# A change to a kernel

A Trainium2 kernel in raw Bass. Each change is traced through the code before it is run; then its result is given, and at the end why.

## The inputs

The reference program's inputs, by name, type and shape:

~~~text
x: float32 [32, 56, 128]
ctx_1024: float32 [32, 1500, 128]
mask_BxSxS2_if1: int32 [32, 56, 1500]
g_xattn: float32 [2]
g_ffn: float32 [2]
L0_xattn_qw: float32 [128, 128]
L0_xattn_qb: float32 [128]
L0_xattn_kw: float32 [128, 128]
L0_xattn_kb: float32 [128]
L0_xattn_vw: float32 [128, 128]
L0_xattn_vb: float32 [128]
L0_xattn_ow: float32 [128, 128]
L0_xattn_ob: float32 [128]
L0_ffn_w_ln1: float32 [128]
L0_ffn_Wq: float32 [128, 1024]
L0_ffn_Wkva: float32 [128, 48]
L0_ffn_Wkvb: float32 [16, 512]
L0_ffn_Wo: float32 [1024, 128]
L0_ffn_w_ln2: float32 [128]
L0_ffn_Wgate: float32 [128, 8]
L0_ffn_expert_bias: float32 [8]
L0_ffn_Wg: float32 [8, 128, 64]
L0_ffn_Wu: float32 [8, 128, 64]
L0_ffn_Wd: float32 [8, 64, 128]
L0_ffn_sWg: float32 [1, 128, 64]
L0_ffn_sWu: float32 [1, 128, 64]
L0_ffn_sWd: float32 [1, 64, 128]
L1_xattn_Wq: float32 [128, 128]
L1_xattn_bq: float32 [128]
L1_xattn_Wk: float32 [128, 128]
L1_xattn_bk: float32 [128]
L1_xattn_Wv: float32 [128, 128]
L1_xattn_bv: float32 [128]
L1_xattn_Wo: float32 [128, 128]
L1_xattn_bo: float32 [128]
L1_ffn_Wr: float32 [128, 8]
L1_ffn_W1: float32 [8, 128, 512]
L1_ffn_b1: float32 [8, 512]
L1_ffn_W2: float32 [8, 512, 128]
L1_ffn_b2: float32 [8, 128]
~~~

## The kernel

This version passes the check below. Parts that the changes do not touch are left out, as marked.

~~~python
from contextlib import ExitStack
import numpy as np
import concourse.bass as bass
from concourse import mybir
F32 = mybir.dt.float32
I32 = mybir.dt.int32
U32 = mybir.dt.uint32
BF16 = mybir.dt.bfloat16
ALU = mybir.AluOpType
ACT = mybir.ActivationFunctionType
AX = mybir.AxisListType
C = 128
# ... lines 13 to 16 left out
PAIRS = H // 2
ROWS = 2 * T
# ... lines 19 to 23 left out
SB = 3
SW = KEYS // SB
# ... lines 26 to 41 left out
E = 8
I0 = 64
# ... lines 44 to 50 left out
    def sem(name):
        mine.append(nc.alloc_semaphore(ph + name))
        return mine[-1]
# ... lines 54 to 62 left out
def load_next(block, nxt):
    @block.sync
    def _(sp):
        for dst, src in nxt["loads"]:
            sp.dma_start(dst[tuple(slice(None) for _ in dst.shape)], src).then_inc(nxt["w_dma"], 16)
def norm_phase(nc, res, src_gate, want_rms, ph, nxt):
    XT, XN, UPD = res["XT"], res["XN"], res["UPD"]
    tokens = res["tokens"]
    W, N = chunks_of(tokens)
    with ExitStack() as ctx:
        sem = phase_semaphores(nc, ctx, ph)
        sb = lambda n, s: ctx.enter_context(nc.sbuf_tensor(ph + n, s, F32))
        assert N <= 4
        NT, PER = tokens // ROWS, W // ROWS
# ... lines 77 to 95 left out
        block = ctx.enter_context(nc.Block())
        load_next(block, nxt)
        def cols(n):
            return slice(n * W, n * W + W)
        @block.gpsimd
        def _(pool):
            pool.memset(ones[:, :], 1.0).then_inc(ones_ready, 1)
        @block.tensor
        def _(pe):
            def squares_mean(rnd):
                for n in range(N):
                    pe.wait_ge(sq_ready, rnd * N + n + 1)
                    for t in range(PER):
                        mm = pe.matmul(var_ps[0:ROWS, n * PER + t:n * PER + t + 1], sq[:, n, t * ROWS:(t + 1) * ROWS], res["avg"][:, 0:1], start=True, stop=True)
                mm.then_inc(var_done, 1)
            def widen(rnd):
                for n in range(N):
                    pe.wait_ge(diag_ready, rnd * N + n + 1)
                    pe.matmul(mean_ps[:, n, 0:W], ones[:, :], diag[:, n, :, :].rearrange("r t q -> r (t q)"), start=True, stop=True).then_inc(wide_done, 1)
            for n in range(N):
                if src_gate is not None:
                    pe.wait_ge(x_ready, n + 1)
                pe.matmul(mean_ps[:, n, 0:W], res["avg"][:, :], XT[:, cols(n)], start=True, stop=True).then_inc(mean_done, 1)
            squares_mean(0)
            pe.wait_ge(ones_ready, 1)
            widen(0)
            if want_rms is not None:
                squares_mean(1)
                widen(1)
        @block.scalar
        def _(act):
            for n in range(N):
                act.wait_ge(dev_ready, n + 1)
                act.activation(sq[:, n, :], dev[:, n, :], ACT.Square).then_inc(sq_ready, 1)
            act.wait_ge(var_done, 1)
            act.activation(sd[:, :], var_ps[0:ROWS, 0:NT], ACT.Sqrt, bias=res["eps"][0:ROWS, 0:1]).then_inc(sd_ready, 1)
            if want_rms is not None:
                for n in range(N):
                    act.wait_ge(xn_ready, n + 1)
                    act.activation(sq[:, n, :], XN[:, cols(n)], ACT.Square).then_inc(sq_ready, 1)
                act.wait_ge(var_done, 2)
                act.activation(sd[:, :], var_ps[0:ROWS, 0:NT], ACT.Sqrt, bias=res["eps"][0:ROWS, 0:1]).then_inc(sd_ready, 1)
        @block.vector
        def _(dve):
# ... lines 140 to 144 left out
                    dve.tensor_tensor(diag[:, n, :, :], res["ident"][0:ROWS, 0:ROWS].unsqueeze(1).to_broadcast([ROWS, PER, ROWS]),
                                      sd[:, n * PER:(n + 1) * PER].unsqueeze(2).to_broadcast([ROWS, PER, ROWS]), ALU.mult).then_inc(diag_ready, 1)
# ... lines 147 to 164 left out
def load_phase(nc, res, ins, ph):
    with ExitStack() as ctx:
        sem = phase_semaphores(nc, ctx, ph)
# ... lines 168 to 170 left out
        block = ctx.enter_context(nc.Block())
# ... lines 172 to 174 left out
        def _(sp):
            for dst, src in todo:
                sp.dma_start(dst[:, :], src).then_inc(loaded, 16)
            sp.dma_start(qsel32[:, :, :], ins["qsel"]).then_inc(loaded, 16)
            sp.dma_start(res["gather"][:, :, :, :], ins["gather"]).then_inc(loaded, 16)
            sp.wait_ge(loaded, 16 * (len(todo) + 2))
        @block.vector
        def _(dve):
            dve.memset(res["avg"][:, :], 1.0 / C).then_inc(made, 1)
            dve.memset(res["eps"][:, :], EPS).then_inc(made, 1)
            dve.wait_ge(loaded, 16 * (len(todo) + 2))
            dve.tensor_copy(res["qsel"][:, :, :], qsel32[:, :, :]).then_inc(made, 1)
            dve.tensor_copy(res["identb"][:, :], res["ident"][:, :]).then_inc(made, 1)
        @block.scalar
        def _(act):
            act.wait_ge(loaded, 16 * (len(todo) + 2))
            act.activation(res["gates"][:, :], res["gates"][:, :], ACT.Tanh).then_inc(made, 1)
# ... lines 192 to 194 left out
def xattn_phase(nc, res, w, now, mask, ph):
    XN, UPD, B = res["XN"], res["UPD"], res["B"]
    tokens = res["tokens"]
    masked = mask is not None
    W, N = chunks_of(tokens)
    HALF = PAIRS // 2
    THIRDS = PAIRS * SB
    with ExitStack() as ctx:
        sem = phase_semaphores(nc, ctx, ph)
        sb = lambda n, s, d=F32: ctx.enter_context(nc.sbuf_tensor(ph + n, s, d))
        pb = lambda n, s: ctx.enter_context(nc.psum_tensor(ph + n, s, F32))
# ... lines 206 to 256 left out
        krest_ready = sem("krest_ready")
# ... lines 258 to 270 left out
        mT_ready = sem("mT_ready")
# ... lines 272 to 281 left out
        out_taken = sem("out_taken")
# ... lines 283 to 292 left out
        block = ctx.enter_context(nc.Block())
# ... lines 294 to 315 left out
        def _(sp):
# ... lines 317 to 342 left out
            sp.wait_ge(k2_ready, SB)
# ... lines 344 to 348 left out
            def batch(i, s, first, last):
                b = 2 * i + s
                final_pair = isinstance(i, int) and i == B // 2 - 1
                if not last:
                    sp.wait_ge(k2_ready, SB * (b + 2))
# ... lines 354 to 364 left out
        def _(pool):
# ... lines 366 to 374 left out
            def split_keys(b, s):
                for u in range(SB):
                    cols = slice(u * SW, (u + 1) * SW)
                    pool.wait_ge(krest_ready, SB * b + u + 1)
                    pool.tensor_tensor(kpart[:, s, 1, cols], krest[:, u, :], zero[:, 0:1].to_broadcast([C, SW]), ALU.add).then_inc(k1_ready, 1)
                    pool.wait_ge(k1_ready, SB * b + u + 1)
                    pool.tensor_tensor(kpart[:, s, 2, cols], krest[:, u, :], kpart[:, s, 1, cols], ALU.subtract).then_inc(k2_ready, 1)
            def make_mask(i, s, early_one):
# ... lines 383 to 386 left out
                pool.tensor_scalar(maskb[:, s, :].bitcast(F32), maskb[:, s, :], 0.0, MASKED, ALU.is_equal, ALU.mult).then_inc(mask_ready, 1)
            def make_pen0(b):
# ... lines 389 to 392 left out
                pool.tensor_scalar(pen0[:, :, :], maskT[:, :, :], 0.0, MASKED, ALU.is_equal, ALU.mult).then_inc(pen0_ready, 1)
            def make_pen(b, s, free):
# ... lines 395 to 397 left out
                pool.tensor_tensor(pen[:, s, :, :], pen0[:, :, :], live[:, :].unsqueeze(1).to_broadcast([C, KCH, T]), ALU.mult).then_inc(pen_ready, 1)
# ... lines 399 to 417 left out
        def _(pe):
            def keys(s, u):
                pe.matmul(m0_ps[:, 0:SW], wk[:, :], ctxT[:, s, u * SW:(u + 1) * SW], start=True, stop=True).then_inc(k_done, 1)
            def values(s, u):
                for jj in range(VJ):
                    j = u * VJ + jj
                    m = keys_of(j)
                    mm = pe.matmul(m1_ps[0:m, jj * C:(jj + 1) * C], ctxT[:, s, j * KC:j * KC + m], wv[:, :], start=True, stop=True)
                mm.then_inc(v_done, 1)
            def sum_penalties(b):
                pe.wait_ge(pen0_ready, b + 1)
                for j in range(KCH):
                    mm = pe.matmul(m0_ps[:, 0:T], ones[:, 0:C], pen0[:, j, :], start=(j == 0), stop=(j == KCH - 1))
                mm.then_inc(live_done, 1)
            def place_queries(b):
# ... lines 433 to 436 left out
                for p in range(PAIRS):
                    x = qlive[:, p // 2, :] if masked else qstack[:, p // 2, b * T:(b + 1) * T]
                    mm = pe.matmul(m1_ps[:, p * T:(p + 1) * T], res["qsel"][:, p % 2, :], x, start=True, stop=True)
                mm.then_inc(qpack_done, 1)
            def turn_maxima(b, g):
                bank = (m0_ps, m1_ps)[g]
                pe.wait_ge(mpart_ready, 2 * b + g + 1)
                for tt in range(HALF):
                    for r in (0, QW):
                        mm = pe.matmul(bank[r:r + 2, tt * T:(tt + 1) * T], mpart[:, g * HALF + tt, :], res["identb"][:, r:r + T], start=True, stop=True)
                mm.then_inc(mT_done, 1)
            def row_scores(i, s, t, k, first):
                b = 2 * i + s
                m = THIRDS * b + SB * t + k
                if t == 0 and k == 0:
                    pe.wait_ge(qpack_ready, 2 * b + 2)
                if b == 1 and t == 0 and k == 0:
                    pe.wait_ge(ones_dma, 64)
                if t % HALF == 0 and k == 0:
                    pe.wait_ge(kpack_dma[s][t // HALF], 16 * SLOTS * (i + 1))
                if not (first and t == 0 and k < 2):
                    pe.wait_ge(s_taken, m - 1)
                pe.matmul(row_ps[:, (SB * t + k) % 2, 0:SW], qpack[:, s, t, :, :].rearrange("x h q -> x (h q)"),
                          kpack[:, s, t, k * SW:(k + 1) * SW], start=True, stop=True).then_inc(s_done, 1)
            def key_scores(b, s, t, banks, first):
                n = PAIRS * b + t
                if t % HALF == 0 and banks[0] == 0:
                    pe.wait_ge(mT_ready, 4 * b + 2 * (t // HALF) + 2)
                    if masked and t == 0:
# ... lines 466 to 468 left out
                for k in banks:
                    whole = [j for j in range(k * TB, (k + 1) * TB) if keys_of(j) == KC]
                    for group in ([j for j in range(k * TB, (k + 1) * TB) if keys_of(j) < KC], whole):
# ... lines 472 to 474 left out
                        if masked:
                            pe.matmul(sT_ps[0:m, k, c0:c0 + len(group) * ROWS].rearrange("x (j h q) -> x j h q", h=2, q=T), res["identb"][:, 0:m],
                                      pen[:, s, j0:j0 + len(group), :].unsqueeze(2).to_broadcast([C, len(group), 2, T]), start=True, stop=False)
                        for j in group:
                            c = (j - k * TB) * ROWS
                            mm = pe.matmul(sT_ps[0:m, k, c:c + ROWS].rearrange("x (h q) -> x h q", q=T), kpack[:, s, t, j * KC:j * KC + m], qpack[:, s, t, :, 0:T],
                                           start=not masked, stop=(not masked or j == group[-1]))
                mm.then_inc(t_done, 1)
            def weigh(b, s, t, first):
                n = PAIRS * b + t
                pe.wait_ge(p_ready, 2 * n + 2)
                if t == 0:
                    pe.wait_ge(v_ready, SB * (b + 1))
                    if not first:
                        pe.wait_ge(pv_taken, 2 * b)
                if t == HALF:
                    pe.wait_ge(pv_taken, 2 * b + 1)
                for j in range(KCH):
                    g = j % 4
                    m = keys_of(j)
                    mm = pe.matmul(pv_ps[32 * g:32 * g + 32, (t % HALF) * ROWS:(t % HALF + 1) * ROWS], vx[0:m, s, j, t, :], pT[0:m, t % 2, j * ROWS:(j + 1) * ROWS], start=(j < 4), stop=(j >= KCH - 4))
                mm.then_inc(pv_done, 1)
# ... lines 497 to 507 left out
            def batch(i, s, first, last):
                b = 2 * i + s
                for t in range(PAIRS):
                    row_scores(i, s, t, 0, first)
                    if t == 0 and not last:
                        if not first:
                            pe.wait_ge(ctx_dma[1 - s], 16 * (i + s))
                        if b:
                            pe.wait_ge(mT_ready, 4 * b - 2)
                        keys(1 - s, 0)
                    if t == 1 and not last:
                        pe.wait_ge(krest_ready, SB * (b + 1) + 1)
                        keys(1 - s, 1)
                    if t == 2 and not last:
                        pe.wait_ge(krest_ready, SB * (b + 1) + 2)
                        keys(1 - s, 2)
                    if t == 3:
                        pe.wait_ge(v_ready, SB * b + 1)
                        values(s, 1)
                    if t == 4:
                        pe.wait_ge(v_ready, SB * b + 2)
                        values(s, 2)
                    if t == 5 and not last:
                        pe.wait_ge(v_ready, SB * b + 3)
                        place_queries(b + 1)
                    if t >= 5:
                        key_scores(b, s, t - 5, (0, 1), first)
                    elif not first:
                        key_scores(b - 1, 1 - s, t + PAIRS - 5, (0, 1), False)
                    row_scores(i, s, t, 1, first)
                    if t >= 5:
                        key_scores(b, s, t - 5, (2,), first)
                    elif not first:
                        key_scores(b - 1, 1 - s, t + PAIRS - 5, (2,), False)
                    if t == 6 and not first:
                        if last:
                            pe.wait_ge(v_ready, SB * b + 3)
# ... lines 545 to 566 stand in the diff
                        elif masked:
                            pe.wait_ge(qlive_ready, b + 2)
# ... lines 569 to 574 stand in the diff
            for n in range(N):
                pe.matmul(query_bank(n), wq[:, :], XN[:, n * W:(n + 1) * W], start=True, stop=True).then_inc(q_done, 1)
            for u in range(SB):
                if u:
                    pe.wait_ge(krest_ready, u)
                keys(0, u)
            pe.wait_ge(q2_ready, N)
            pe.wait_ge(set_up, SETUPS)
            for bank in (sT_ps[:, 0, :], sT_ps[:, 1, :], sT_ps[:, 2, :], m1_ps[:, :]):
                pe.matmul(bank, qpack[:, 0, 0, :, :].rearrange("x h q -> x (h q)"), ones[:, 0:512], start=True, stop=True)
            pe.wait_ge(krest_ready, SB)
            if masked:
                sum_penalties(0)
            place_queries(0)
            pe.wait_ge(ones_dma, 32)
            every_batch(batch)
            b = B - 1
            for t in range(6):
                if t == 0:
                    pe.wait_ge(out_taken, b)
                    turn_maxima(b, 1)
                if t < 5:
                    key_scores(b, 1, t + PAIRS - 5, (0, 1), False)
                    key_scores(b, 1, t + PAIRS - 5, (2,), False)
                weigh(b, 1, t + PAIRS - 6, False)
            pe.wait_ge(mT_ready, 4 * b + 4)
            select(b)
            project(b)
        @block.scalar
        def _(act):
# ... lines 605 to 612 left out
            def take_keys(b, s, u, packed):
                act.wait_ge(k_done, SB * b + u + 1)
# ... lines 615 to 618 left out
            def load_context(b, s):
                act.wait_ge(v_done, SB * (b - 1))
                act.dma_start(ctxT[:, s, :], w["ctxT"][bass.ds(b, 1), :, :].rearrange("a c k -> (a c) k")).then_inc(ctx_dma[s], 16)
            def take_values(b, s, u):
                act.wait_ge(v_done, SB * b + u + 1)
                act.activation(vx[:, s, u * VJ:(u + 1) * VJ, :, 0:2 * DH], m1_ps[:, :].rearrange("k (j p d) -> k j p d", p=PAIRS, d=2 * DH), ACT.Copy).then_inc(v_ready, 1)
            def take_queries(b, s):
                act.wait_ge(qpack_done, b + 1)
                for hh in range(2):
                    r = slice(hh * QW, hh * QW + QW)
                    act.activation(qpack[r, s, :, hh, 0:T], m1_ps[r, 0:PAIRS * T].rearrange("x (p q) -> x p q", q=T), ACT.Copy).then_inc(qpack_ready, 1)
            def take_maxima(b, s, g):
                bank = (m0_ps, m1_ps)[g]
                act.wait_ge(mT_done, 2 * b + g + 1)
                for hh in range(2):
                    r = slice(hh * QW, hh * QW + 2)
                    act.activation(qpack[r, s, g * HALF:(g + 1) * HALF, hh, 0:T], bank[r, 0:HALF * T].rearrange("x (p q) -> x p q", q=T), ACT.Copy).then_inc(mT_ready, 1)
            def take_pv(b, half):
                act.wait_ge(pv_done, PAIRS * b + HALF * (half + 1))
                act.activation(pv_sb[:, half, :], pv_ps[:, 0:HALF * ROWS], ACT.Copy).then_inc(pv_taken, 1)
# ... lines 639 to 641 left out
            def take_out(b):
                act.wait_ge(out_done, b + 1)
                act.activation(UPD[:, bass.ds(b * T, T)], m1_ps[:, 0:T], ACT.Identity, bias=bias[:, 2:3]).then_inc(out_taken, 1)
            def batch(i, s, first, last):
                b = 2 * i + s
                for t in range(PAIRS):
                    if t < SB and not last:
# ... lines 649 to 651 left out
                    if t == 5 and not last:
# ... lines 653 to 655 left out
                    elif not first:
# ... lines 657 to 674 left out
            for n in range(N):
                cols = slice(n * W, (n + 1) * W)
                act.wait_ge(q32_ready, n + 1)
                act.activation(qpart[:, 0, cols], q32[:, cols], ACT.Copy).then_inc(q0_ready, 1)
            for u in range(SB):
                take_keys(0, 0, u, None)
            for n in range(N):
                cols = slice(n * W, (n + 1) * W)
                act.wait_ge(qrest_ready, n + 1)
                act.activation(qpart[:, 1, cols], q32[:, cols], ACT.Copy).then_inc(q1_ready, 1)
# ... lines 685 to 698 left out
        def _(dve):
            def take_scores(b, s, t, k):
# ... lines 701 to 704 left out
                if masked:
# ... lines 706 to 708 left out
                    dve.tensor_tensor_reduce(scratch[:, turn, :], bank, maskb[:, s, k * SW:(k + 1) * SW].bitcast(F32), 1.0, -3.0e38, ALU.add, ALU.max, mxp[:, t, k:k + 1]).then_inc(s_taken, 1)
                else:
                    dve.tensor_reduce(mxp[:, t, k:k + 1], bank, AX.X, ALU.max).then_inc(s_taken, 1)
            def split_maxima(b, g):
                cols = slice(g * HALF, (g + 1) * HALF)
                n = 2 * b + g + 1
                dve.wait_ge(s_taken, THIRDS * b + SB * HALF * (g + 1))
                if masked:
                    dve.tensor_reduce(nmax0[:, :], mxp[:, cols, :], AX.X, ALU.max, negate=True).then_inc(nmax0_ready, 1)
                    dve.wait_ge(nmax0_ready, n)
                    dve.scalar_tensor_tensor(nmax[:, :], nmax0[:, :], -MASKED / 2, nmax0[:, :], ALU.is_lt, ALU.mult).then_inc(nmax_step, 1)
                else:
                    dve.tensor_reduce(nmax[:, :], mxp[:, cols, :], AX.X, ALU.max, negate=True).then_inc(nmax_step, 1)
                dve.wait_ge(nmax_step, n)
                dve.tensor_copy(mpart[:, cols, 0], nmax[:, :]).then_inc(mcast_ready, 1)
                dve.wait_ge(mcast_ready, n)
                dve.tensor_tensor(mpart[:, cols, 1], nmax[:, :], mpart[:, cols, 0], ALU.subtract).then_inc(mpart_ready, 1)
            def rest_of_keys(b, s, u):
                dve.wait_ge(k0_ready, SB * b + u + 1)
                if not (isinstance(b, int) and b == 0):
                    dve.wait_ge(k2_ready, SB * (b - 1) + u + 1)
                dve.scalar_tensor_tensor(krest[:, u, :], m0_ps[:, 0:SW], bias[:, 1:2], kpart[:, s, 0, u * SW:(u + 1) * SW], ALU.add, ALU.subtract).then_inc(krest_ready, 1)
            def find_live(b):
# ... lines 732 to 735 left out
                dve.scalar_tensor_tensor(qlive[:, :, :], m0_ps[0:3 * PAIR_ROWS, 0:T].unsqueeze(1).to_broadcast([3 * PAIR_ROWS, GROUPS, T]), MASKED * (KEYS - 0.5), qstack[:, :, bass.ds(b * T, T)], ALU.is_gt, ALU.mult).then_inc(qlive_ready, 1)
            def normalise(b):
# ... lines 738 to 740 left out
                dve.tensor_tensor(o_nrm[:, :], m1_ps[:, 0:ROWS], rrec[:, :], ALU.mult).then_inc(onrm_ready, 1)
            def join_heads(b):
                dve.wait_ge(oTa_ready, b + 1)
                dve.scalar_tensor_tensor(oT[:, :], o_nrm[:, T:ROWS], res["headsel"][:, 1:2], oTa[:, :], ALU.mult, ALU.add).then_inc(oT_ready, 1)
            def batch(i, s, first, last):
                b = 2 * i + s
                for t in range(PAIRS):
                    for k in range(SB):
# ... lines 749 to 751 left out
                        if k == 1 and t < SB and not last:
# ... lines 753 to 757 left out
                    if t == 3 and masked and not last:
                        find_live(b + 1)
            dve.wait_ge(w_dma, W_ALL)
            for n in range(N):
                dve.wait_ge(q_done, n + 1)
                cols = slice(n * W, (n + 1) * W)
                dve.tensor_scalar(q32[:, cols], query_bank(n), bias[:, 0:1], float(DH) ** -0.5, ALU.add, ALU.mult).then_inc(q32_ready, 1)
            for n in range(N):
                cols = slice(n * W, (n + 1) * W)
                dve.wait_ge(q32_ready, n + 1)
                dve.wait_ge(q0_ready, n + 1)
                dve.tensor_tensor(q32[:, cols], q32[:, cols], qpart[:, 0, cols], ALU.subtract).then_inc(qrest_ready, 1)
            for u in range(SB):
                rest_of_keys(0, 0, u)
            for n in range(N):
                cols = slice(n * W, (n + 1) * W)
                dve.wait_ge(qrest_ready, n + 1)
                dve.wait_ge(q1_ready, n + 1)
                dve.tensor_tensor(qpart[:, 2, cols], q32[:, cols], qpart[:, 1, cols], ALU.subtract).then_inc(q2_ready, 1)
            if masked:
# ... lines 778 to 783 left out
def rms_phase(nc, res, src, dst, w, ph, nxt):
    W, N = chunks_of(res["tokens"])
    NT, PER = res["tokens"] // ROWS, W // ROWS
    with ExitStack() as ctx:
        sem = phase_semaphores(nc, ctx, ph)
        sb = lambda n, s: ctx.enter_context(nc.sbuf_tensor(ph + n, s, F32))
        sq = sb("sq", [C, N, W])
        ones = sb("ones", [ROWS, C])
        sd = sb("sd", [ROWS, NT])
        diag = sb("diag", [ROWS, N, PER, ROWS])
        ms_ps = ctx.enter_context(nc.psum_tensor(ph + "ms", [C, 512], F32))
        wide_ps = ctx.enter_context(nc.psum_tensor(ph + "wide", [C, N, 512], F32))
# ... lines 796 to 803 left out
        block = ctx.enter_context(nc.Block())
        load_next(block, nxt)
        @block.gpsimd
        def _(pool):
            pool.memset(ones[:, :], 1.0).then_inc(ones_ready, 1)
        @block.tensor
        def _(pe):
            for n in range(N):
                pe.wait_ge(sq_ready, n + 1)
                for t in range(PER):
                    mm = pe.matmul(ms_ps[0:ROWS, n * PER + t:n * PER + t + 1], sq[:, n, t * ROWS:(t + 1) * ROWS], res["avg"][:, 0:1], start=True, stop=True)
            mm.then_inc(ms_done, 1)
            pe.wait_ge(ones_ready, 1)
            for n in range(N):
                pe.wait_ge(diag_ready, n + 1)
                pe.matmul(wide_ps[:, n, 0:W], ones[:, :], diag[:, n, :, :].rearrange("r t q -> r (t q)"), start=True, stop=True).then_inc(wide_done, 1)
        @block.scalar
        def _(act):
            for n in range(N):
                act.activation(sq[:, n, :], src[:, n * W:(n + 1) * W], ACT.Square).then_inc(sq_ready, 1)
            act.wait_ge(ms_done, 1)
            act.activation(sd[:, :], ms_ps[0:ROWS, 0:NT], ACT.Sqrt, bias=res["eps"][0:ROWS, 0:1]).then_inc(sd_ready, 1)
        @block.vector
        def _(dve):
            dve.wait_ge(sd_ready, 1)
            dve.reciprocal(sd[:, :], sd[:, :]).then_inc(rrms_ready, 1)
            dve.wait_ge(rrms_ready, 1)
            for n in range(N):
                dve.tensor_tensor(diag[:, n, :, :], res["ident"][0:ROWS, 0:ROWS].unsqueeze(1).to_broadcast([ROWS, PER, ROWS]),
                                  sd[:, n * PER:(n + 1) * PER].unsqueeze(2).to_broadcast([ROWS, PER, ROWS]), ALU.mult).then_inc(diag_ready, 1)
            for n in range(N):
                dve.wait_ge(wide_done, n + 1)
                dve.scalar_tensor_tensor(dst[:, n * W:(n + 1) * W], src[:, n * W:(n + 1) * W], w, wide_ps[:, n, 0:W], ALU.mult, ALU.mult).then_inc(dst_ready, 1)
class Steps:
    def __init__(self, eng, sem):
        self.eng, self.sem, self.n = eng, sem, 0
    def __call__(self, ins):
# ... lines 841 to 855 stand in the diff
        ("wgate", [C, E], w["wgate"]), ("ebias", [ROWS, E], w["ebias"]), ("iota", [ROWS, E], w["iota"]),
        ("wg", [C, G, C], w["wg"]),
        ("wu", [C, G, C], w["wu"]),
        ("wd", [C, G, C], w["wd"])])
def moe_phase(nc, res, now, ph):
    HN, UPD = res["HN"], res["UPD"]
    tokens = res["tokens"]
    NT = tokens // ROWS
# ... lines 864 to 869 stand in the diff
        pb = lambda n, s: ctx.enter_context(nc.psum_tensor(ph + n, s, F32))
# ... lines 871 to 884 stand in the diff
        y_ps = pb("y_ps", [C, 512])
        r_ps = pb("r_ps", [C, 512])
        w_dma, NW = now["w_dma"], now["all"]
        logits_done = sem("logits_done")
        max_off = sem("max_off")
# ... lines 890 to 899 stand in the diff
        y_done = sem("y_done")
        y_taken = sem("y_taken")
# ... lines 902 to 961 stand in the diff
            step(dve.tensor_reduce(stat[:, :], probs[:, :, :], AX.X, ALU.max))
            dve.tensor_tensor(probs[:, :, :], probs[:, :, :], each(stat[:, :]), ALU.subtract).then_inc(max_off, 1)
            dve.wait_ge(exp_ready, 1)
# ... lines 965 to 990 stand in the diff
def expert_ffn_weights(nc, ctx, w, ph):
    return next_weights(nc, ctx, ph, [("wr", [C, E], w["wr"]), ("iota", [C, E], w["iota1"]), ("b2", [E, C], w["b2"]),
                                      ("w1", [C, E, F1], w["w1"]), ("w2", [C, E, FB, C], w["w2"])])
def expert_ffn_phase(nc, res, now, w, gate, out, ph):
    XT, XN = res["XT"], res["XN"]
    tokens, B = res["tokens"], res["B"]
    M = 64
    GROUP = 4
    with ExitStack() as ctx:
        sem = phase_semaphores(nc, ctx, ph)
        sb = lambda n, s, d=F32: ctx.enter_context(nc.sbuf_tensor(ph + n, s, d))
        pb = lambda n, s: ctx.enter_context(nc.psum_tensor(ph + n, s, F32))
        wr, iota, b2, w1, w2 = (now["t"][name] for name in ("wr", "iota", "b2", "w1", "w2"))
        ones = sb("ones", [B, M])
        pooled = sb("pooled", [C, B])
        lg = sb("lg", [B, 8])
        best = sb("best", [B, 8])
        where = sb("where", [B, 8], U32)
        wheref = sb("wheref", [B, 8])
        one_hot = sb("one_hot", [B, 2, 32])
        wt = sb("wt", [B, 4])
        comb = sb("comb", [B, E])
        combT = sb("combT", [E, B])
        diag = sb("diag", [B, 2, B])
        chosen = sb("chosen", [96, 2, B], BF16)
        b1x = sb("b1x", [96, F1])
        b1t = sb("b1t", [96, F1], BF16)
        b1u = sb("b1u", [96, F1], BF16)
        b1p = sb("b1p", [96, F1], BF16)
        factor = sb("factor", [C, B])
# ... lines 1021 to 1024 left out
        hid = sb("hid", [C, 2, F1])
# ... lines 1026 to 1029 left out
        y_ps = pb("y_ps", [C, 2, 512])
# ... lines 1031 to 1048 left out
        comb_ready = sem("comb_ready")
        combT_done = sem("combT_done")
        combT_ready = sem("combT_ready")
        spread = sem("spread")
# ... lines 1053 to 1057 left out
        hid_ready = sem("hid_ready")
        t_done = sem("t_done")
        hidT_ready = sem("hidT_ready")
        y_done = sem("y_done")
# ... lines 1062 to 1065 left out
        block = ctx.enter_context(nc.Block())
        @block.sync
        def _(sp):
            sp.wait_ge(b1_zero, 1)
            for g in range(3):
                sp.dma_start(b1x[32 * g:32 * g + E, :], w["b1"]).then_inc(b1_dma, 16)
            for q in range(B // GROUP):
                cols = slice(q * GROUP * T, (q + 1) * GROUP * T)
                sp.wait_ge(x_ready, GROUP * (q + 1))
                sp.dma_start(out[:, cols], XT[:, cols]).then_inc(stored, 16)
            sp.wait_ge(stored, 16 * (B // GROUP))
        @block.gpsimd
        def _(pool):
            pool.memset(b1x[:, :], 0.0).then_inc(b1_zero, 1)
            pool.memset(XN[:, tokens:tokens + M - T], 0.0).then_inc(pad_ready, 1)
            pool.memset(ones[:, :], 1.0).then_inc(pad_ready, 1)
            pool.wait_ge(b1_zero, 1)
            pool.wait_ge(pad_ready, 2)
            pool.tensor_copy(both[0:M, :], res["ident"][0:M, 0:M]).then_inc(both_ready, 1)
            pool.tensor_copy(both[M:C, :], res["ident"][M:C, M:C]).then_inc(both_ready, 1)
            pool.wait_ge(both_ready, 2)
            pool.wait_ge(b1_dma, 48)
            pool.tensor_copy(b1t[:, :], b1x[:, :]).then_inc(b1_step, 1)
            pool.wait_ge(b1_step, 1)
            pool.tensor_tensor(b1x[:, :], b1x[:, :], b1t[:, :], ALU.subtract).then_inc(b1_step, 1)
            pool.tensor_copy(b1p[0:32, :], b1t[0:32, :]).then_inc(b1_ready, 1)
            pool.wait_ge(b1_ready, 1)
            pool.wait_ge(b1_step, 2)
            pool.tensor_copy(b1u[:, :], b1x[:, :]).then_inc(b1_step, 1)
            pool.wait_ge(b1_step, 3)
            pool.tensor_copy(b1p[32:64, :], b1u[32:64, :]).then_inc(b1_ready, 1)
            pool.wait_ge(b1_ready, 2)
            pool.tensor_tensor(b1p[64:96, :], b1x[64:96, :], b1u[64:96, :], ALU.subtract).then_inc(b1_ready, 1)
        @block.tensor
        def _(pe):
            ident = res["ident"]
            pe.wait_ge(w_dma, NW)
            pe.wait_ge(pooled_ready, 1)
            pe.matmul(h_ps[0:B, 0, 0:E], pooled[:, :], wr[:, :], start=True, stop=True).then_inc(logits_done, 1)
# ... lines 1105 to 1109 left out
            def up(b):
# ... lines 1111 to 1116 left out
                if b >= 2:
                    pe.wait_ge(hid_ready, b - 1)
# ... lines 1119 to 1124 left out
            def turn(b):
                pe.wait_ge(hid_ready, b + 1)
# ... lines 1127 to 1131 left out
            def down(b):
                pe.wait_ge(hidT_ready, b + 1)
                pe.wait_ge(w2c_ready, 2 * b + 2)
                if b >= 2:
                    pe.wait_ge(y_ready, 2 * b - 2)
                for f in range(FB):
                    for k in range(2):
                        mm = pe.matmul(y_ps[M * k:M * k + M, b % 2, 0:C], hidT[:, b % 2, f, M * k:M * k + M], w2c[:, b % 2, k, f, :], start=(f == 0), stop=(f == FB - 1))
                mm.then_inc(y_done, 1)
# ... lines 1141 to 1145 left out
            for b in range(B + 3):
                if b < B:
                    up(b)
                if b == 0:
# ... lines 1150 to 1153 left out
                    mm.then_inc(spread, 1)
                    pe.wait_ge(comb_ready, 1)
                    pe.matmul(o_ps[0:E, 1, 0:B], comb[:, :], ident[0:B, 0:B], start=True, stop=True).then_inc(combT_done, 1)
# ... lines 1157 to 1160 left out
                if b == 1:
                    pe.wait_ge(factor_ready, 1)
                    pe.wait_ge(combT_ready, 1)
                    pe.matmul(o_ps[:, 0, 0:B], b2[:, :], combT[:, :], start=True, stop=True).then_inc(spread, 1)
# ... lines 1165 to 1170 left out
        def _(act):
            act.wait_ge(diff_ready, 1)
            act.activation(wt[:, 0:1], wt[:, 0:1], ACT.Exp).then_inc(exp_ready, 1)
            def copy_w2(b):
                if b >= 2:
                    act.wait_ge(y_done, b - 1)
                for k in range(2):
                    e = act.value_load(where[b:b + 1, k:k + 1], min_val=0, max_val=E - 1)
                    act.activation(w2c[:, b % 2, k, :, :], w2[:, bass.ds(e, 1), :, :].rearrange("x a f c -> x (a f) c"), ACT.Copy).then_inc(w2c_ready, 1)
            act.wait_ge(w_dma, NW)
            act.wait_ge(where_ready, 1)
            for b in range(B):
                act.wait_ge(h_done, b + 1)
                if b >= 2:
                    act.wait_ge(t_done, b - 1)
                act.activation(hid[:, b % 2, :], h_ps[:, b % 2, :], ACT.Gelu).then_inc(hid_ready, 1)
                copy_w2(b)
        @block.vector
        def _(dve):
            step = Steps(dve, route)
# ... lines 1191 to 1194 left out
            dve.tensor_scalar(pooled[:, :], pooled[:, :], 1.0 / T, None, ALU.mult).then_inc(pooled_ready, 1)
# ... lines 1196 to 1199 left out
            dve.max_index(where[:, :], best[:, :], lg[:, :]).then_inc(where_ready, 1)
# ... lines 1201 to 1209 left out
            dve.tensor_tensor(one_hot[:, 1, 0:E], iota[0:B, :], wheref[:, 1:2].to_broadcast([B, E]), ALU.is_equal).then_inc(hot_ready, 1)
            dve.tensor_tensor(wt[:, 0:1], best[:, 1:2], best[:, 0:1], ALU.subtract).then_inc(diff_ready, 1)
            copy_w1(0)
            dve.wait_ge(hot_done, 1)
            dve.tensor_copy(chosen[:, :, :], h_ps[0:96, 1, 0:2 * B].rearrange("x (k b) -> x k b", k=2)).then_inc(chosen_ready, 1)
# ... lines 1215 to 1218 left out
            dve.tensor_tensor(diag[:, :, :], res["ident"][0:B, 0:B].unsqueeze(1).to_broadcast([B, 2, B]), wt[:, 2:4].unsqueeze(2).to_broadcast([B, 2, B]), ALU.mult).then_inc(diag_ready, 1)
# ... lines 1220 to 1242 left out
            def take_out(b):
                cols = slice(b * T, (b + 1) * T)
# ... lines 1245 to 1271 left out
def self_attention_phase(nc, res, now, ph):
    XN, HN, UPD = res["XN"], res["HN"], res["UPD"]
    NT = res["B"] // 2
    with ExitStack() as ctx:
        sem = phase_semaphores(nc, ctx, ph)
        sb = lambda n, s, d=F32: ctx.enter_context(nc.sbuf_tensor(ph + n, s, d))
        pb = lambda n, s: ctx.enter_context(nc.psum_tensor(ph + n, s, F32))
# ... lines 1279 to 1297 left out
        u_ps = pb("u_ps", [C, 512])
# ... lines 1299 to 1324 left out
        out_taken = sem("out_taken")
        block = ctx.enter_context(nc.Block())
# ... lines 1327 to 1344 left out
        def _(pool):
# ... lines 1346 to 1372 left out
        def _(pe):
# ... lines 1374 to 1448 left out
        def _(act):
            def slot(i, s):
                m = 2 * i + s
                if exists(m - 2):
                    act.wait_ge(sub_ready, m - 1)
                    act.activation(s_sb[:, s, :], s_sb[:, s, :], ACT.Exp, scale=float(NOPE + ROPE) ** -0.5).then_inc(e_ready, 1)
                if exists(m - 3):
                    act.wait_ge(pT_done, m - 2)
                    act.activation(pT[:, 1 - s, :].rearrange("r (k w) -> r k w", k=2), s_ps[0:ROWS, :, :], ACT.Copy).then_inc(pT_ready, 1)
                if exists(m - 1):
                    for b in range(2):
                        src = HN[:, bass.ds((m - 1) * ROWS + b * T, T)]
                        ins = act.activation(hs2[:, 1 - s, b, :, :], src.unsqueeze(1).to_broadcast([C, 2, T]), ACT.Copy)
                    ins.then_inc(hs_ready, 1)
                if exists(m - 3):
                    act.wait_ge(u_done, m - 2)
                    act.activation(uT[:, 1 - s, :], u_ps[:, 0:2 * ROWS], ACT.Copy).then_inc(u_ready, 1)
            over_slots(act, slot)
        @block.vector
        def _(dve):
# ... lines 1469 to 1481 left out
            def slot(i, s):
# ... lines 1483 to 1504 left out
                if exists(m - 4):
                    dve.wait_ge(out_done, m - 3)
                    cols = bass.ds((m - 4) * ROWS, ROWS)
# ... lines 1508 to 1568 left out
def lay_out_experts0(Wg, Wu, Wd, sWg, sWu, sWd):
    z = np.zeros((C, I0), np.float32)
    pair = lambda a: a.reshape(E // 2, 2, C, I0).transpose(2, 0, 1, 3).reshape(C, E // 2, C)
    up = lambda a, s: np.ascontiguousarray(np.concatenate([pair(a), np.concatenate([s[0], z], 1)[:, None]], 1))
    down = np.concatenate([Wd.reshape(E // 2, C, C).transpose(1, 0, 2), np.concatenate([sWd[0], z.T], 0)[:, None]], 1)
# ... lines 1574 to 1577 left out
        sb = lambda n, s: ctx.enter_context(nc.sbuf_tensor(n, s, F32))
        res = {"B": B, "tokens": tokens}
        for name, shape in (("XT", [C, tokens]), ("XN", [C, tokens + 8]), ("UPD", [C, tokens]), ("HN", [C, tokens]), ("gates", [C, 4]), ("avg", [C, C]), ("eps", [C, 1]),
                            ("ident", [C, C]), ("headsel", [C, 2]), ("gather", [C, 2, 2, 32]), ("rmsw", [C, 2])):
# ... lines 1582 to 1647 left out
    got = run_bass_kernel_spmd(nc, [{"in_" + k: v for k, v in arrays.items()}], core_ids=[0]).results[0]["outT"]
    return np.ascontiguousarray(got.T).reshape(B, T, C)
~~~

## The check

Each version is built for the chip and then run in the instruction-level simulator with its race detector on. The run must end, and the outputs must be finite and agree with the reference within bounds. A version can fail by a data race, a semaphore race, a deadlock, NaN or inf, wrong values, a read of memory that it has not written, or a refusal by the build. The simulator fills memory that was never written with NaN and refuses most reads of bytes that still belong to an earlier tile.

## Change 1, to the kernel above

~~~diff
--- before.py
+++ after.py
@@ -545,22 +545,6 @@
                         else:
                             pe.wait_ge(qpack_ready, 2 * b + 4)
                         select(b - 1)
-                    if t >= 6:
-                        weigh(b, s, t - 6, first)
-                    elif not first:
-                        weigh(b - 1, 1 - s, t + PAIRS - 6, False)
-                    row_scores(i, s, t, 2, first)
-                    if t == 0 and not first:
-                        if b > 1:
-                            pe.wait_ge(out_taken, b - 1)
-                        turn_maxima(b - 1, 1)
-                    if t == 1:
-                        if not first:
-                            pe.wait_ge(mT_ready, 4 * b)
-                        values(s, 0)
-                    if t == 3 and masked and not last:
-                        pe.wait_ge(krest_ready, SB * (b + 1) + 3)
-                        sum_penalties(b + 1)
                     if t == 4:
                         if last:
                             pe.wait_ge(mT_ready, 4 * b - 2)
@@ -569,6 +553,22 @@
                         else:
                             pe.wait_ge(krest_ready, SB * (b + 1) + 3)
                         turn_maxima(b, 0)
+                    if t >= 6:
+                        weigh(b, s, t - 6, first)
+                    elif not first:
+                        weigh(b - 1, 1 - s, t + PAIRS - 6, False)
+                    if t == 0 and not first:
+                        if b > 1:
+                            pe.wait_ge(out_taken, b - 1)
+                        turn_maxima(b - 1, 1)
+                    row_scores(i, s, t, 2, first)
+                    if t == 1:
+                        if not first:
+                            pe.wait_ge(mT_ready, 4 * b)
+                        values(s, 0)
+                    if t == 3 and masked and not last:
+                        pe.wait_ge(krest_ready, SB * (b + 1) + 3)
+                        sum_penalties(b + 1)
                     if t == 7 and not first:
                         project(b - 1)
             pe.wait_ge(w_dma, W_ALL)
@@ -841,15 +841,16 @@
         self.n += 1
         ins.then_inc(self.sem, 1)
         self.eng.wait_ge(self.sem, self.n)
-def top_two(dve, step, values, best, where, wheref, iota, one_hot):
-    rows, tiles = values.shape[0], values.shape[1]
-    for t in range(tiles):
-        step(dve.max(best[:, t, :], values[:, t, :]))
-        step(dve.max_index(where[:, t, :], best[:, t, :], values[:, t, :]))
-    step(dve.tensor_copy(wheref, where))
-    io = iota.unsqueeze(1).to_broadcast([rows, tiles, E])
+def choose_two(dve, step, probs, rest, cand, best, first, iota, each):
+    x = probs
     for k in range(2):
-        step(dve.tensor_tensor(one_hot[:, k, :, :], io, wheref[:, :, k:k + 1].to_broadcast([rows, tiles, E]), ALU.is_equal))
+        step(dve.tensor_reduce(best[:, k, :], x, AX.X, ALU.max))
+        step(dve.tensor_tensor(cand, x, each(best[:, k, :]), ALU.is_equal))
+        step(dve.scalar_tensor_tensor(cand, cand, -float(E), iota, ALU.mult, ALU.add))
+        step(dve.tensor_reduce(first, cand, AX.X, ALU.min))
+        step(dve.tensor_tensor(cand, cand, each(first), ALU.is_equal))
+        step(dve.scalar_tensor_tensor(rest, cand, -4.0, x, ALU.mult, ALU.add))
+        x = rest
 def moe_weights(nc, ctx, w, ph):
     G = E // 2 + 1
     return next_weights(nc, ctx, ph, [
@@ -864,6 +865,8 @@
     W, N = chunks_of(tokens)
     G = E // 2 + 1
     units = [(n, q) for n in range(N) for q in range(G)]
+    LEAD = 4
+    RING = LEAD + 2
     with ExitStack() as ctx:
         sem = phase_semaphores(nc, ctx, ph)
         sb = lambda n, s, d=F32: ctx.enter_context(nc.sbuf_tensor(ph + n, s, d))
@@ -871,14 +874,13 @@
         wgate, ebias, iota, wg, wu, wd = (now["t"][name] for name in ("wgate", "ebias", "iota", "wg", "wu", "wd"))
         probs = sb("probs", [ROWS, NT, E])
         stat = sb("stat", [ROWS, NT])
-        best = sb("best", [ROWS, NT, 8])
-        where = sb("where", [ROWS, NT, 8], U32)
-        wheref = sb("wheref", [ROWS, NT, 8])
-        one_hot = sb("one_hot", [ROWS, 2, NT, E])
+        best = sb("best", [ROWS, 2, NT])
+        first = sb("first", [ROWS, NT])
+        cand = sb("cand", [ROWS, NT, E])
+        rest = sb("rest", [ROWS, NT, E])
         comb = sb("comb", [ROWS, NT, E + 1])
-        comb_wide = sb("comb_wide", [ROWS, NT, (E + 1) * I0])
-        sg = sb("sg", [C, 2, W])
-        hid = sb("hid", [C, 2, W])
+        hid = sb("hid", [C, RING, W])
+        up = sb("up", [C, RING, W])
         g_ps = pb("g_ps", [C, 2, 512])
         u_ps = pb("u_ps", [C, 2, 512])
         c_ps = pb("c_ps", [C, 2, 512])
@@ -890,10 +892,8 @@
         exp_ready = sem("exp_ready")
         route = sem("route")
         comb_ready = sem("comb_ready")
-        wide_even = sem("wide_even")
-        wide_odd = sem("wide_odd")
         g_done = sem("g_done")
-        sg_ready = sem("sg_ready")
+        up_ready = sem("up_ready")
         c_done = sem("c_done")
         hu_ready = sem("hu_ready")
         hid_ready = sem("hid_ready")
@@ -902,60 +902,63 @@
         block = ctx.enter_context(nc.Block())
         def width(q):
             return C if q < G - 1 else I0
+        def y_bank(n):
+            return (y_ps, r_ps)[n % 2][:, 0:W]
         @block.tensor
         def _(pe):
             pe.wait_ge(w_dma, NW)
             for t in range(NT):
                 mm = pe.matmul(r_ps[0:ROWS, t * E:(t + 1) * E], HN[:, t * ROWS:(t + 1) * ROWS], wgate[:, :], start=True, stop=True)
             mm.then_inc(logits_done, 1)
+            def gate_up(k):
+                n, q = units[k]
+                m = width(q)
+                x = HN[:, n * W:(n + 1) * W]
+                if k >= 2:
+                    pe.wait_ge(up_ready, 2 * (k - 1))
+                pe.matmul(g_ps[0:m, k % 2, 0:W], wg[:, q, 0:m], x, start=True, stop=True)
+                pe.matmul(u_ps[0:m, k % 2, 0:W], wu[:, q, 0:m], x, start=True, stop=True).then_inc(g_done, 1)
+            def spread(k):
+                n, q = units[k]
+                m = width(q)
+                if k == 0:
+                    pe.wait_ge(comb_ready, 1)
+                if k >= 2:
+                    pe.wait_ge(hid_ready, k - 1)
+                for tt in range(W // ROWS):
+                    chosen = comb[:, n * (W // ROWS) + tt, 2 * q:2 * q + m // I0]
+                    mm = pe.transpose(c_ps[0:m, k % 2, tt * ROWS:(tt + 1) * ROWS], chosen.unsqueeze(2).to_broadcast([ROWS, m // I0, I0]), res["ident"][0:ROWS, 0:ROWS])
+                mm.then_inc(c_done, 1)
             def down(k):
                 n, q = units[k]
                 m = width(q)
                 pe.wait_ge(hid_ready, k + 1)
-                if q == 0 and n:
-                    pe.wait_ge(y_taken, n)
-                pe.matmul(y_ps[:, 0:W], wd[0:m, q, :], hid[0:m, k % 2, :], start=(q == 0), stop=(q == G - 1)).then_inc(y_done, 1)
-            for k, (n, q) in enumerate(units):
-                m = width(q)
-                x = HN[:, n * W:(n + 1) * W]
-                if k >= 2:
-                    pe.wait_ge(hu_ready, k - 1)
-                pe.matmul(g_ps[0:m, k % 2, 0:W], wg[:, q, 0:m], x, start=True, stop=True)
-                pe.matmul(u_ps[0:m, k % 2, 0:W], wu[:, q, 0:m], x, start=True, stop=True).then_inc(g_done, 1)
-                if k >= 2:
-                    pe.wait_ge(hid_ready, k - 1)
-                for tt in range(W // ROWS):
-                    tile = n * (W // ROWS) + tt
-                    if q == 0:
-                        pe.wait_ge(wide_odd if tile % 2 else wide_even, tile // 2 + 1)
-                    wide = comb_wide[:, tile, q * C:q * C + m]
-                    mm = pe.transpose(c_ps[0:m, k % 2, tt * ROWS:(tt + 1) * ROWS], wide, res["ident"][0:ROWS, 0:ROWS])
-                mm.then_inc(c_done, 1)
-                if k:
-                    down(k - 1)
-            down(len(units) - 1)
-        @block.gpsimd
-        def _(pool):
-            pool.wait_ge(comb_ready, 1)
-            for t in range(0, NT, 2):
-                pool.tensor_copy(comb_wide[:, t, :].rearrange("r (e i) -> r e i", i=I0), comb[:, t, :].unsqueeze(2).to_broadcast([ROWS, E + 1, I0])).then_inc(wide_even, 1)
+                if q == 0 and n >= 2:
+                    pe.wait_ge(y_taken, n - 1)
+                pe.matmul(y_bank(n), wd[0:m, q, :], hid[0:m, k % RING, :], start=(q == 0), stop=(q == G - 1)).then_inc(y_done, 1)
+            for k in range(len(units) + LEAD + 1):
+                if k < len(units):
+                    gate_up(k)
+                if 0 <= k - LEAD < len(units):
+                    spread(k - LEAD)
+                if 0 <= k - LEAD - 1 < len(units):
+                    down(k - LEAD - 1)
         @block.scalar
         def _(act):
             act.wait_ge(max_off, 1)
             act.activation(probs[:, :, :], probs[:, :, :], ACT.Exp).then_inc(exp_ready, 1)
-            act.wait_ge(comb_ready, 1)
-            for t in range(1, NT, 2):
-                act.activation(comb_wide[:, t, :].rearrange("r (e i) -> r e i", i=I0), comb[:, t, :].unsqueeze(2).to_broadcast([ROWS, E + 1, I0]), ACT.Copy).then_inc(wide_odd, 1)
             for k, (n, q) in enumerate(units):
                 m = width(q)
                 act.wait_ge(g_done, k + 1)
-                if k >= 2:
-                    act.wait_ge(hu_ready, k - 1)
-                act.activation(sg[0:m, k % 2, :], g_ps[0:m, k % 2, 0:W], ACT.Silu).then_inc(sg_ready, 1)
+                if k >= RING:
+                    act.wait_ge(y_done, k - RING + 1)
+                act.activation(hid[0:m, k % RING, :], g_ps[0:m, k % 2, 0:W], ACT.Silu).then_inc(up_ready, 1)
+                act.activation(up[0:m, k % RING, :], u_ps[0:m, k % 2, 0:W], ACT.Copy).then_inc(up_ready, 1)
         @block.vector
         def _(dve):
             step = Steps(dve, route)
             each = lambda v: v.unsqueeze(2).to_broadcast([ROWS, NT, E])
+            step(dve.memset(comb[:, :, E:E + 1], 1.0))
             dve.wait_ge(w_dma, NW)
             dve.wait_ge(logits_done, 1)
             step(dve.tensor_tensor(probs[:, :, :], r_ps[0:ROWS, 0:NT * E].rearrange("r (t e) -> r t e", e=E), ebias[:, :].unsqueeze(1).to_broadcast([ROWS, NT, E]), ALU.add))
@@ -965,26 +968,23 @@
             step(dve.tensor_reduce(stat[:, :], probs[:, :, :], AX.X, ALU.add))
             step(dve.reciprocal(stat[:, :], stat[:, :]))
             step(dve.tensor_tensor(probs[:, :, :], probs[:, :, :], each(stat[:, :]), ALU.mult))
-            top_two(dve, step, probs[:, :, :], best[:, :, :], where[:, :, :], wheref[:, :, :], iota[:, :], one_hot[:, :, :, :])
-            step(dve.tensor_tensor(stat[:, :], best[:, :, 0], best[:, :, 1], ALU.add))
+            choose_two(dve, step, probs[:, :, :], rest[:, :, :], cand[:, :, :], best[:, :, :], first[:, :], iota[:, :].unsqueeze(1).to_broadcast([ROWS, NT, E]), each)
+            step(dve.tensor_tensor(stat[:, :], best[:, 0, :], best[:, 1, :], ALU.add))
             step(dve.reciprocal(stat[:, :], stat[:, :]))
-            step(dve.tensor_tensor(one_hot[:, 0, :, :], one_hot[:, 0, :, :], one_hot[:, 1, :, :], ALU.add))
-            step(dve.tensor_tensor(probs[:, :, :], probs[:, :, :], one_hot[:, 0, :, :], ALU.mult))
-            step(dve.memset(comb[:, :, E:E + 1], 1.0))
+            step(dve.scalar_tensor_tensor(probs[:, :, :], rest[:, :, :], 0.0, probs[:, :, :], ALU.is_lt, ALU.mult))
             dve.tensor_tensor(comb[:, :, 0:E], probs[:, :, :], each(stat[:, :]), ALU.mult).then_inc(comb_ready, 1)
             def take(n):
                 dve.wait_ge(y_done, (n + 1) * G)
                 cols = slice(n * W, (n + 1) * W)
-                dve.tensor_tensor(UPD[:, cols], UPD[:, cols], y_ps[:, 0:W], ALU.add).then_inc(y_taken, 1)
+                dve.tensor_tensor(UPD[:, cols], UPD[:, cols], y_bank(n), ALU.add).then_inc(y_taken, 1)
             for k, (n, q) in enumerate(units):
                 m = width(q)
-                dve.wait_ge(sg_ready, k + 1)
-                if k >= 2:
-                    dve.wait_ge(y_done, k - 1)
-                dve.tensor_tensor(hid[0:m, k % 2, :], sg[0:m, k % 2, :], u_ps[0:m, k % 2, 0:W], ALU.mult).then_inc(hu_ready, 1)
+                h = hid[0:m, k % RING, :]
+                dve.wait_ge(up_ready, 2 * (k + 1))
+                dve.tensor_tensor(h, h, up[0:m, k % RING, :], ALU.mult).then_inc(hu_ready, 1)
                 dve.wait_ge(hu_ready, k + 1)
                 dve.wait_ge(c_done, k + 1)
-                dve.tensor_tensor(hid[0:m, k % 2, :], hid[0:m, k % 2, :], c_ps[0:m, k % 2, 0:W], ALU.mult).then_inc(hid_ready, 1)
+                dve.tensor_tensor(h, h, c_ps[0:m, k % 2, 0:W], ALU.mult).then_inc(hid_ready, 1)
                 if q == 0 and n:
                     take(n - 1)
             take(N - 1)
~~~

### Trace

1. Hunks in order.
 - Cross-attention `batch` on the tensor queue: in slot t, `turn_maxima(b, 0)` (t == 4, `m0_ps`) moves ahead of `weigh` and `row_scores(i, s, t, 2)`. `turn_maxima(b - 1, 1)` (t == 0, `m1_ps`) moves ahead of `row_scores(..., 2)`. `values(s, 0)` and `sum_penalties` keep their place behind it.
 - `top_two` becomes `choose_two`.
 - `LEAD = 4`, `RING = 6`; `best`, `first`, `cand`, `rest` replace the index tiles. `comb_wide` and `sg` go, `hid` becomes a ring of 6, and `up` is new.
 - Semaphores `wide_even`, `wide_odd`, `sg_ready` go; `up_ready` arrives.
 - The tensor, scalar and vector MoE loops are rewritten, `r_ps` doubles as an output bank, and the pool block goes.
 - Routing arithmetic is rewritten, and the `comb` memset moves to the front.

2. Cross-attention, t == 0, b = 1. Does the earlier `turn_maxima(0, 1)` wait for something behind it? It waits `mpart_ready >= 2`, fed by `split_maxima(0, 1)`, which needs `s_taken >= THIRDS*0 + SB*HALF*2`, the whole of batch 0. `row_scores(1, t=0, k=1)` has already waited `s_taken >= m - 1 = THIRDS`, so that count has been met.
 The remaining need is that the vector queue reaches the split before it waits for the (t=0, k=2) scores. The calling lines (749 to 751, 753 to 757) are left out, so the position is not settled; a call after k=2 would deadlock.

3. t == 4. `split_maxima(b, 0)` needs `THIRDS*b + SB*HALF`. With HALF = 4 that is every score through t = 3, all issued on the tensor queue earlier. The moved waits `qlive_ready` and `krest_ready` of the next batch belong to work issued in t <= 3, and `mT_ready 4*b - 2` belongs to `turn_maxima(b - 1, 0)`, issued in the previous batch. The same left-out lines decide whether the split comes before take (4, 2).
 `m0_ps` ownership: `sum_penalties(b + 1)` at t == 3 still precedes `turn_maxima(b, 0)`, and `qlive_ready` guards its reader in the masked case. `weigh` uses `pv_ps`, and row scores use `row_ps`. `values(s, 0)` at t == 1 still waits `mT_ready >= 4*b`. No bank changes owner without its old wait.

4. `choose_two`. Round 0: `cand` = 1 at each maximum, then `cand*(-8) + iota`. Maxima become negative distinct values and the rest are 0..7. The `min` is therefore the first maximum, and `is_equal` leaves one 1. `rest = -4*cand + x` puts the chosen entry at p - 4.
 Round 1 reads `rest`, finds the second maximum, and subtracts 4 from it in place, same element for same element. Then `rest < 0` holds for exactly two entries, since probabilities are at least 0. `best[:, 0]` and `best[:, 1]` hold the two probabilities. The numbers agree with the old one-hot product. `iota` was compared with indices before, so it holds 0..7. Every operation runs through `step`, which waits for its own completion.

5. `comb`. The memset of column E is waited for by `step`; the later `comb_ready` increment follows it on the vector queue. The tensor queue waits `comb_ready >= 1` at `spread(0)`, and later spreads follow in queue order. All nine columns are written before a read.

6. `spread` operand. For q = 0..3, columns 2q and 2q+1, broadcast to [ROWS, 2, 64]; for q = 4, column 8, broadcast to [ROWS, 1, 64]. Flattened, row i of the output gets column 2q + i // 64, as `comb_wide` held. Is a three-dimensional, zero-step input legal for `transpose`? The pattern's partitions come from dim 0, and later dims are element steps along the partition, which the Trainium skill's SBUF page describes as the operand form. fp32 to fp32 output is right for a transpose. A builder shape check on the third dimension is not visible, and the Trainium skill does not say. This remains a risk.

7. `gate_up` banks. k = 2 waits `up_ready >= 2`: both scalar reads of unit 0 (g and u) are done. k = 7 waits 12: units 0..5, and bank 1's last user was unit 5. Last unit the same way. Closed by `pe.wait_ge(up_ready, 2 * (k - 1))`.

8. `c_ps`. `spread(2)` waits `hid_ready >= 1`, the vector read of `c_ps[..., 0]` by unit 0. `spread(7)` waits 6, covering unit 5. Closed.

9. Ring slots. Does scalar unit 6 overwrite `hid` slot 0 too early? It waits `y_done >= 1`, meaning `down(0)` has finished reading. `down(0)` waited `hid_ready >= 1`, raised by the vector's last touch of that slot and after its read of `up` slot 0. Unit 11 waits 6, so `down(5)` is done. Both buffers are covered transitively. Each `hid` and `up` slot is written on partitions 0:m before the vector reads the same 0:m, after `up_ready >= 2*(k+1)`.

10. Liveness of the pipeline. At iteration K, `gate_up(K)` needs scalar unit K-2, which needs `y_done >= K-7`, that is `down(K-8)`, issued at iteration K-3. `spread(K-4)` needs `hid_ready` through unit K-6, whose spread was at K-2. `down(K-5)` needs unit K-5, spread at K-1. Iteration 4 blocks in `spread(0)` on `comb_ready`; the scalar queue did its `Exp` before the units, so routing is not held. `gate_up(4)` needs only scalar units 0..2, all of them free of ring waits. No cycle.

11. Output banks. n = 0 uses `y_ps`, n = 1 `r_ps`. Logits were in `r_ps`; their vector read precedes any `hid_ready`, which `down` waits on. n = 2 waits `y_taken >= 1`, raised by take(0). Vector calls take(0) after unit G = 5, needing `y_done >= 5`, `down(4)` at iteration 9. Before it stand `gate_up(9)`, needing scalar unit 7 (`y_done >= 2`), and `spread(5)`, needing `hid_ready >= 4`. Both are earlier, so it proceeds. The final `take(N - 1)` waits `N*G` and is met by the last `down`. Accumulation groups run one bank at a time, each group with its own start and stop.

12. Space. PSUM is 2+2+2+1+1 = 8 banks as before. `hid` and `up` at W = 512 take 24 KiB against 8 KiB, while `comb_wide` gives back 2304 bytes per tile, and the new routing tiles are small. Growth is small.

13. Weighing. The MoE rewrite closes at every slot and bank. Two points stay open: the vector order around the moved `turn_maxima`, a deadlock if the split follows k = 2, and the shape of the transpose input, a possible build refusal. Neither is shown to fail by a printed line. The riskiest new access is the scalar write into `hid[k % RING]`, closed by `act.wait_ge(y_done, k - RING + 1)`. The forecast is a pass, with deadlock the leading alternative.

Verdict before the run: it passes the check (chance of passing: 66 in 100).

### Result

The version was refused by the build.

~~~text
AssertionError: matmul: the stationary operand (lhsT) lowers to [[144, 112], [1, 2], [0, 64]], which must be a [K, M] pattern with exactly one free dimension (got 3 dims including the partition dim); slice or rearrange lhsT so its free dims merge (the compiler back end: "RHS AP can only have one free dimension")
  line 1600, in build_program: moe_phase(nc, res, now, "p6_")
  line 907, in moe_phase: @block.tensor
  line 943, in _: spread(k - LEAD)
  line 930, in spread: mm = pe.transpose(c_ps[0:m, k % 2, tt * ROWS:(tt + 1) * ROWS], chosen.unsqueeze(2).to_broadcast([ROWS, m // I0, I0]), res["ident"][0:ROWS, 0:ROWS])
~~~

## Trying a fix

Step 6 left this as a risk: `chosen.unsqueeze(2).to_broadcast(...)` lowers to two free dimensions, `[1, 2]` and `[0, 64]`, and two-expert units cannot merge them. A repair can use one single-step stationary pattern per expert; transposing each half separately supplies it without restoring `comb_wide`.

~~~diff
--- before.py
+++ after.py
@@ -927,6 +927,7 @@
                     pe.wait_ge(hid_ready, k - 1)
                 for tt in range(W // ROWS):
-                    chosen = comb[:, n * (W // ROWS) + tt, 2 * q:2 * q + m // I0]
-                    mm = pe.transpose(c_ps[0:m, k % 2, tt * ROWS:(tt + 1) * ROWS], chosen.unsqueeze(2).to_broadcast([ROWS, m // I0, I0]), res["ident"][0:ROWS, 0:ROWS])
+                    for h in range(m // I0):
+                        chosen = comb[:, n * (W // ROWS) + tt, 2 * q + h:2 * q + h + 1]
+                        mm = pe.transpose(c_ps[h * I0:(h + 1) * I0, k % 2, tt * ROWS:(tt + 1) * ROWS], chosen.to_broadcast([ROWS, I0]), res["ident"][0:ROWS, 0:ROWS])
                 mm.then_inc(c_done, 1)
             def down(k):
~~~

Each stationary operand becomes `[[144, 112], [0, 64]]`, one free dimension. The halves start at PSUM partitions 0 and 64, a placement `down` of the expert phase already uses, and together write all of 0:m. `c_done` still rises once per unit, on the last transpose, so no count changes. What weighs against a pass is a possible refusal of the zero step, and the left-out vector order around the moved `turn_maxima`, where a late split would deadlock. Chance of passing: 77 in 100.

The patched version was refused by the build.

~~~text
DOES NOT COMPILE: (Matmult: I-15992)Source Kernel "kernel:"File "kernel.py",line 931 [INTERNAL_ERROR] [NCC_IBIR151] PSUM partition on transpose matrix multiplication outputs must be 0, got partition 64 instead!
[cut]
~~~

### A second try, on top of the first

The run shows that the first fault is gone: the zero-step operand is no longer refused. The patch fell short on the output. The message, whose stack is cut, names PSUM partition 64 at line 931, the `pe.transpose` of the patched `spread`. With `I0 = 64` and h = 1, its output is `c_ps[64:128, ...]`, while an fp32 transpose must start at partition 0. An ordinary matmul may start there: `down` in the expert phase writes `y_ps[M * k:M * k + M, ...]` with `M = 64`. A repair can place the second expert's 64 rows at 64:128 without transpose mode. `pe.matmul` with the same stationary operand and the identity as moving operand gives the same product, and `combT` is already made so. Each output stands alone, so it takes `start=True, stop=True`. No other printed transpose writes above partition 0.

~~~diff
--- before.py
+++ after.py
@@ -929,5 +929,5 @@
                     for h in range(m // I0):
                         chosen = comb[:, n * (W // ROWS) + tt, 2 * q + h:2 * q + h + 1]
-                        mm = pe.transpose(c_ps[h * I0:(h + 1) * I0, k % 2, tt * ROWS:(tt + 1) * ROWS], chosen.to_broadcast([ROWS, I0]), res["ident"][0:ROWS, 0:ROWS])
+                        mm = pe.matmul(c_ps[h * I0:(h + 1) * I0, k % 2, tt * ROWS:(tt + 1) * ROWS], chosen.to_broadcast([ROWS, I0]), res["ident"][0:ROWS, 0:ROWS], start=True, stop=True)
                 mm.then_inc(c_done, 1)
             def down(k):
~~~

The output at partition 64 is legal for a matmul, and the sum over K has one nonzero term, so each value is the chosen weight up to fp32 matmul rounding. Every output is its own group on its own columns, so clearing the bits loses no sum. The last matmul still raises `c_done` once. The position of the left-out vector split around the moved `turn_maxima` remains the main risk, now untested by either build refusal. Chance of passing: 80 in 100.

The patched version passed the check.

The patch cures the fault: the run confirms that two 64-row matmuls per pair of experts and tile build and give values within bounds, and that the moved `turn_maxima` does not deadlock; the patched version was not run on a chip. It keeps `comb_wide` and the pool copies out, and gives up transpose mode and one instruction per tile. The first try's appeal to `down` was true of a matmul's output only, so it did not cover a transpose. The second try's "on its own columns" is false of the two halves of one tile: both write columns `tt * ROWS:(tt + 1) * ROWS`, on partitions 0:64 and 64:128. No sum is lost, because no output is accumulated over more than one matmul. What the first message refused was the number of free dimensions, not the zero step.

## Why change 1 failed

Two rules decide the case, and the build's messages show both: outside `perf_mode=DoubleRow`, a stationary operand must merge to exactly one free dimension, and an fp32 transpose's output starts at PSUM partition 0. Change 1 broke only the first; the first try broke the second. The Trainium skill's TensorE page gives a transpose as `in.T @ identity` and a matmul as `lhsT.T @ rhs`, so the transpose's input sits in the stationary slot. Before the change both rules held: `wide` was a unit-step slice of `comb_wide`, and one transpose wrote all of `c_ps[0:m, ...]`.

On a chip. The build refuses this version, so no program exists and nothing reaches a chip.

The trace in hindsight. Step 6 reached the right line and went wrong on it. It wrote "Flattened, row i of the output gets column 2q + i // 64", but nothing in the line flattens the pattern, and steps 1 and 0 cannot flatten. It supported legality with the general operand form, which is wider than what the stationary slot accepts. It did leave a builder shape check as an open risk, and step 13 then ranked that below a deadlock and forecast a pass. The patched version passes with the moved `turn_maxima` in place, so that deadlock does not occur.

The printed code gave a hint: stationary operands are single runs, while multi-dimensional broadcasts such as `pen[...]` sit in the moving slot. The removed transpose read a flat `wide`. For the second fault, the printed outputs at partition 64, as in the expert phase's `down`, come from `pe.matmul`, and the removed transpose wrote from partition 0.

Step 12 assumed W = 512. The first message's 112 rows and 16 tiles (a row of 144 elements at 9 per tile), with `assert N <= 4` and a 512-column bank, give W = 448. `hid` and `up` take 21 KiB against 7 KiB for the old `hid` and `sg`, and `comb_wide` gave back 36 KiB (16 tiles of 2304 bytes). These buffers shrank overall, so the step's "Growth is small" is false.

To carry over. When a change gives a matmul or transpose a new operand view, such as a broadcast in place of a written-out buffer, write its [step, count] list and see which matmul slot takes it: outside `perf_mode=DoubleRow`, a stationary operand, which includes a transpose's input, must merge to one free dimension. If the operation is then split by output rows, check the start partition too: an fp32 transpose must write from PSUM partition 0, while a plain fp32 matmul may write from 64.
